# Pacing of the sync engine's input loads and the place of the result stores in its slot order

A Trainium2 kernel in raw Bass, reviewed for correctness before it was run.

## The reference

~~~python
import numpy as np
import jax
import jax.numpy as jnp
def _softmax(x, axis=-1):
    return jax.nn.softmax(x, axis=axis)
def _gelu(x):
    return jax.nn.gelu(x, approximate=True)
def _silu(x):
    return jax.nn.silu(x)
def _sigmoid(x):
    return jax.nn.sigmoid(x)
def _layernorm(x, axis=-1, eps=1e-5):
    m = jnp.mean(x, axis=axis, keepdims=True)
    v = jnp.var(x, axis=axis, keepdims=True)
    return (x - m) / jnp.sqrt(v + eps)
def _scatter_add(tgt, idx, src, axis=0):
    return tgt.at[idx].add(src)
def _segment_sum(src, seg, n):
    return jax.ops.segment_sum(src, seg, n)
kernel_name = 'mk_vit_tower_cls_d1_tok_img256_3e24b0'
def setup_inputs(seed: int = 0):
    np.random.seed(seed)
    _w = jnp.asarray
    def _rec_inputs():
        import jax
        import jax.numpy as jnp
        _rk = jax.random.key(seed)
        x = (-0.000125008 + 0.999885 * jax.random.normal(jax.random.fold_in(_rk, 1), (32, 256, 64, 64), jnp.float32))
        cls_tok = 0.02 * jax.random.normal(jax.random.fold_in(_rk, 5), (1, 1, 256), jnp.float32)
        return x, cls_tok
    x, cls_tok = _rec_inputs()
    def _L0_tok_setup():
        import jax, jax.numpy as jnp
        import numpy as np
        B, C, H, W = (32, 256, 64, 64)
        STRIDE, HEADS = (4, 8)
        def _ln(x, w, b):
            mu = x.mean(-1, keepdims=True)
            var = ((x - mu) ** 2).mean(-1, keepdims=True)
            return (x - mu) * jax.lax.rsqrt(var + 1e-05) * w + b
        key = jax.random.key(seed)
        ks = jax.random.split(key, 4)
        return {'features': jax.random.normal(ks[0], (B, C, H, W), dtype=jnp.float32), 'ln_q_w': jnp.ones((C,), jnp.float32), 'ln_q_b': jnp.zeros((C,), jnp.float32), 'Wq': jax.random.normal(ks[1], (C, C), dtype=jnp.float32) * 0.02, 'ln_kv_w': jnp.ones((C,), jnp.float32), 'ln_kv_b': jnp.zeros((C,), jnp.float32), 'Wkv': jax.random.normal(ks[2], (2 * C, C), dtype=jnp.float32) * 0.02, 'proj_w': jax.random.normal(ks[3], (C, C), dtype=jnp.float32) * 0.02, 'proj_b': jnp.zeros((C,), jnp.float32), 'conv_stride': STRIDE, 'num_heads': HEADS}
    _L0_tok_all = _L0_tok_setup()
    _L0_tok_in = {k: v for k, v in _L0_tok_all.items() if k in ('ln_q_w', 'ln_q_b', 'Wq', 'ln_kv_w', 'ln_kv_b', 'Wkv', 'proj_w', 'proj_b', )}
    del _L0_tok_all
    def _L0_attn_setup():
        import jax, jax.numpy as jnp
        import numpy as np
        SEQ, BATCH, IN, HID = (2048, 64, 256, 256)
        key = jax.random.key(seed)
        k1, k2, k3, k4, k5 = jax.random.split(key, 5)
        s = 1.0 / np.sqrt(HID)
        return {'x_in': jax.random.normal(k1, (SEQ, BATCH, IN), dtype=jnp.float32), 'W_ih': jax.random.uniform(k2, (HID, IN), jnp.float32, -s, s), 'W_hh': jax.random.uniform(k3, (HID, HID), jnp.float32, -s, s), 'b_ih': jax.random.uniform(k4, (HID,), jnp.float32, -s, s), 'b_hh': jax.random.uniform(k5, (HID,), jnp.float32, -s, s)}
    _L0_attn_all = _L0_attn_setup()
    _L0_attn_in = {k: v for k, v in _L0_attn_all.items() if k in ('W_ih', 'W_hh', 'b_ih', 'b_hh', )}
    del _L0_attn_all
    def _L0_ffn_setup():
        import jax, jax.numpy as jnp
        import numpy as np
        NUM_EXPERTS = 8
        TOP_K = 2
        B, S, D = (8, 8192, 256)
        def _moe(tokens, router_w, w1, b1, w2, b2):
            N = tokens.shape[0]
            E = router_w.shape[0]
            logits = tokens.astype(jnp.float32) @ router_w.astype(jnp.float32).T
            probs = jax.nn.softmax(logits, axis=-1)
            rw, re = jax.lax.top_k(probs, TOP_K)
            if TOP_K > 1:
                rw = rw / jnp.maximum(rw.sum(-1, keepdims=True), 1e-12)
            rw = rw.astype(tokens.dtype)
            combine = jnp.zeros((N, E), tokens.dtype).at[jnp.arange(N)[:, None], re].set(rw)
            out = tokens
            for e in range(E):
                h = jax.nn.gelu(tokens @ w1[e] + b1[e], approximate=False)
                y = h @ w2[e] + b2[e]
                out = out + combine[:, e:e + 1] * y
            return out
        key = jax.random.key(seed)
        ks = jax.random.split(key, 4)
        scale = 1.0 / np.sqrt(D).astype(np.float32)
        return {'input_embeddings': jax.random.normal(ks[0], (B, S, D), jnp.float32), 'router_w': jax.random.normal(ks[1], (NUM_EXPERTS, D), jnp.float32) * scale, 'w1': jax.random.normal(ks[2], (NUM_EXPERTS, D, D), jnp.float32) * scale, 'b1': jnp.zeros((NUM_EXPERTS, D), jnp.float32), 'w2': jax.random.normal(ks[3], (NUM_EXPERTS, D, D), jnp.float32) * scale, 'b2': jnp.zeros((NUM_EXPERTS, D), jnp.float32)}
    _L0_ffn_all = _L0_ffn_setup()
    _L0_ffn_in = {k: v for k, v in _L0_ffn_all.items() if k in ('router_w', 'w1', 'b1', 'w2', 'b2', )}
    del _L0_ffn_all
    return {
        "x": x,
        "cls_tok": cls_tok,
        "L0_tok_ln_q_w": _L0_tok_in["ln_q_w"],
        "L0_tok_ln_q_b": _L0_tok_in["ln_q_b"],
        "L0_tok_Wq": _L0_tok_in["Wq"],
        "L0_tok_ln_kv_w": _L0_tok_in["ln_kv_w"],
        "L0_tok_ln_kv_b": _L0_tok_in["ln_kv_b"],
        "L0_tok_Wkv": _L0_tok_in["Wkv"],
        "L0_tok_proj_w": _L0_tok_in["proj_w"],
        "L0_tok_proj_b": _L0_tok_in["proj_b"],
        "L0_attn_W_ih": _L0_attn_in["W_ih"],
        "L0_attn_W_hh": _L0_attn_in["W_hh"],
        "L0_attn_b_ih": _L0_attn_in["b_ih"],
        "L0_attn_b_hh": _L0_attn_in["b_hh"],
        "L0_ffn_router_w": _L0_ffn_in["router_w"],
        "L0_ffn_w1": _L0_ffn_in["w1"],
        "L0_ffn_b1": _L0_ffn_in["b1"],
        "L0_ffn_w2": _L0_ffn_in["w2"],
        "L0_ffn_b2": _L0_ffn_in["b2"],
    }
def reference(x, cls_tok, L0_tok_ln_q_w, L0_tok_ln_q_b, L0_tok_Wq, L0_tok_ln_kv_w, L0_tok_ln_kv_b, L0_tok_Wkv, L0_tok_proj_w, L0_tok_proj_b, L0_attn_W_ih, L0_attn_W_hh, L0_attn_b_ih, L0_attn_b_hh, L0_ffn_router_w, L0_ffn_w1, L0_ffn_b1, L0_ffn_w2, L0_ffn_b2):
    import jax
    import jax.numpy as jnp
    def _L0_tok_ref(features, ln_q_w, ln_q_b, Wq, ln_kv_w, ln_kv_b, Wkv, proj_w, proj_b, conv_stride, num_heads):
        import jax, jax.numpy as jnp
        import numpy as np
        B, C, H, W = (32, 256, 64, 64)
        STRIDE, HEADS = (4, 8)
        def _ln(x, w, b):
            mu = x.mean(-1, keepdims=True)
            var = ((x - mu) ** 2).mean(-1, keepdims=True)
            return (x - mu) * jax.lax.rsqrt(var + 1e-05) * w + b
        s = conv_stride
        b, c, hh, ww = features.shape
        h, w = (hh // s, ww // s)
        hw, n, d = (h * w, s * s, c // num_heads)
        scale = c ** (-0.5)
        x = features.reshape(b, c, h, s, w, s)
        reduce_feats = x.mean((3, 5)).reshape(b, c, hw).transpose(0, 2, 1)
        unf = x.transpose(0, 1, 2, 4, 3, 5).reshape(b, c, hw, n).transpose(0, 2, 3, 1)
        q = _ln(reduce_feats, ln_q_w, ln_q_b) @ Wq.T
        q = q.reshape(b, hw, num_heads, d).transpose(0, 2, 1, 3)
        kv = _ln(unf, ln_kv_w, ln_kv_b) @ Wkv.T
        kv = kv.reshape(b, hw, n, 2, num_heads, d).transpose(3, 0, 4, 1, 2, 5)
        k, v = (kv[0], kv[1])
        attn = jax.nn.softmax(jnp.einsum('bhpd,bhpnd->bhpn', q * scale, k), axis=-1)
        aggre = jnp.einsum('bhpn,bhpnd->bhpd', attn, v)
        aggre = aggre.transpose(0, 2, 1, 3).reshape(b, hw, c)
        return reduce_feats + aggre @ proj_w.T + proj_b
    def _L0_attn_ref(x_in, W_ih, W_hh, b_ih, b_hh):
        import jax, jax.numpy as jnp
        import numpy as np
        SEQ, BATCH, IN, HID = (2048, 64, 256, 256)
        xp = jnp.einsum('tbi,hi->tbh', x_in, W_ih) + b_ih + b_hh
        h0 = jnp.zeros((x_in.shape[1], W_hh.shape[0]), dtype=x_in.dtype)
        def step(h, xp_t):
            h_new = jnp.tanh(xp_t + h @ W_hh.T)
            return (h_new, h_new)
        _, hiddens = jax.lax.scan(step, h0, xp)
        return hiddens
    def _L0_ffn_ref(input_embeddings, router_w, w1, b1, w2, b2):
        import jax, jax.numpy as jnp
        import numpy as np
        NUM_EXPERTS = 8
        TOP_K = 2
        B, S, D = (8, 8192, 256)
        def _moe(tokens, router_w, w1, b1, w2, b2):
            N = tokens.shape[0]
            E = router_w.shape[0]
            logits = tokens.astype(jnp.float32) @ router_w.astype(jnp.float32).T
            probs = jax.nn.softmax(logits, axis=-1)
            rw, re = jax.lax.top_k(probs, TOP_K)
            if TOP_K > 1:
                rw = rw / jnp.maximum(rw.sum(-1, keepdims=True), 1e-12)
            rw = rw.astype(tokens.dtype)
            combine = jnp.zeros((N, E), tokens.dtype).at[jnp.arange(N)[:, None], re].set(rw)
            out = tokens
            for e in range(E):
                h = jax.nn.gelu(tokens @ w1[e] + b1[e], approximate=False)
                y = h @ w2[e] + b2[e]
                out = out + combine[:, e:e + 1] * y
            return out
        b, s, d = input_embeddings.shape
        tokens = input_embeddings.reshape(b * s, d)
        return _moe(tokens, router_w, w1, b1, w2, b2).reshape(b, s, d)
    h = _L0_tok_ref(x, L0_tok_ln_q_w, L0_tok_ln_q_b, L0_tok_Wq, L0_tok_ln_kv_w, L0_tok_ln_kv_b, L0_tok_Wkv, L0_tok_proj_w, L0_tok_proj_b, 4, 8)
    h = jnp.concatenate([jnp.broadcast_to(cls_tok, (h.shape[0], 1, h.shape[2])), h], axis=1)
    h = h + _L0_attn_ref(_layernorm(h, axis=-1), L0_attn_W_ih, L0_attn_W_hh, L0_attn_b_ih, L0_attn_b_hh)
    h = h + _L0_ffn_ref(_layernorm(h, axis=-1), L0_ffn_router_w, L0_ffn_w1, L0_ffn_b1, L0_ffn_w2, L0_ffn_b2)
    return h
_drawn_inputs = setup_inputs
def setup_inputs(seed=0):
    import zlib
    import numpy as np
    out = dict(_drawn_inputs(seed))
    spreads = {'L0_tok_ln_q_w': (1.0, 0.6),
     'L0_tok_ln_q_b': (0.0, 2.0),
     'L0_tok_ln_kv_w': (1.0, 0.2),
     'L0_tok_ln_kv_b': (0.0, 0.1),
     'L0_tok_proj_b': (0.0, 0.1),
     'L0_ffn_b1': (0.0, 0.1),
     'L0_ffn_b2': (0.0, 0.1)}
    factors = {'L0_tok_Wq': 3.915}
    for name, (base, spread) in spreads.items():
        noise = np.random.default_rng([zlib.crc32(name.encode()), seed]).standard_normal(out[name].shape)
        drawn = base * np.exp(spread * noise) if base else spread * noise
        out[name] = jnp.asarray(drawn.astype(out[name].dtype))
    for name, factor in factors.items():
        out[name] = (out[name] * factor).astype(out[name].dtype)
    return out
~~~

## The kernel before

This version passed the check below.

Parts that the change does not touch are left out, as marked.

~~~python
from contextlib import ExitStack
import concourse.bass as bass
from concourse import mybir
P = 128
F32 = mybir.dt.float32
F16 = mybir.dt.float16
ALU = mybir.AluOpType
ACT = mybir.ActivationFunctionType
X = mybir.AxisListType.X
B, C, IMG, STRIDE = 32, 256, 64, 4
HEADS, E = 8, 8
NPIX = STRIDE * STRIDE
D = C // HEADS
CC = C // P
TOKS = (IMG // STRIDE) ** 2
UNITS = B * TOKS // P
HALVES = TOKS // P
GP = P // NPIX
G = P // GP
PIX = P * NPIX
XBUF = 4
TS = 4
SUB = TS * NPIX
SUBS = PIX // SUB
XPARTS = 4
WSC = 64.0
EPS = 1e-5
XC = 3
T_ALL = UNITS + 1
SIZES = [31, 23, 11]
GROUPS = range(len(SIZES))
FIRST = [sum(SIZES[:g]) for g in GROUPS]
WIDE = 2 * P
TILES = [(2 * P * n + E * (WIDE - 1)) // WIDE for n in SIZES]
TILES_ALL = sum(TILES)
NT, NMAX = max(TILES), max(SIZES)
RX = 2
XT, AHEAD = 8, 7
ROUND = 12582912.0
class Turn:
    width = 1
    def __init__(self, j, k):
        self.j, self.k = j, k
        self.two = k % 2
    def count(self, per, plus):
        return self.j * (self.width * per) + (self.k * per + plus)
class Unit(Turn):
    width = XBUF
    def __init__(self, j, k):
        super().__init__(j, k)
        self.x = k % XBUF
        self.c = k % XC
    def before(self, n=1):
        return Unit(self.j, self.k - n)
def wait(eng, sem, unit, per, plus):
    v = unit.count(per, plus)
    if isinstance(v, int) and v <= 0:
        return
    eng.wait_ge(sem, v)
def wait_all(eng, waits):
    values = [(sem, unit.count(per, plus)) for sem, unit, per, plus in waits]
    for _, v in values:
        eng.compute_val(v)
# ... lines 64 to 78 left out
def vit_tower(nc, xc_in, xp_in, cls_tok, ln_q_w, ln_q_b, wqT, ln_kv_w, ln_kv_w_col, ln_kv_b, wk, wvT, projT, proj_b,
              wihT, whhT, b_ih, b_hh, routerT, w1, b1, w2, b2, ident_in, spread_in, fold_in, pick_in, own_in, iota_in, tri_in, tile_in, before_in, out):
    base_dram = nc.dram_tensor("base_dram", [T_ALL, P, C], F32, kind="Internal").ap()
    rows_dram = nc.dram_tensor("rows_dram", [T_ALL, P, C], F32, kind="Internal").ap()
    xs_dram = [nc.dram_tensor(f"xs{g}_dram", [TILES[g] * WIDE, C], F32, kind="Internal").ap() for g in GROUPS]
    ys_dram = [nc.dram_tensor(f"ys{g}_dram", [TILES[g] * WIDE, C], F32, kind="Internal").ap() for g in GROUPS]
    ctx = ExitStack()
    with ctx:
        def sb(name, shape, dt=F32):
            return ctx.enter_context(nc.sbuf_tensor(name, shape, dt))
        def sem(name):
            return ctx.enter_context(nc.semaphore(name))
# ... lines 91 to 131 left out
        def sa(name, shape, dt=F32):
            return stage_a.enter_context(nc.sbuf_tensor(name, shape, dt))
# ... lines 134 to 140 left out
        lkv_w = sa("lkv_w", [P, CC])
        lkv_b = sa("lkv_b", [P, CC])
        qb_col = sa("qb_col", [P, CC])
        wq_s = sa("wq_s", [P, CC, C])
        wk_s = sa("wk_s", [P, CC, C])
        wv_s = sa("wv_s", [P, CC, C])
        pj_s = sa("pj_s", [P, CC, C])
        ih_s = sa("ih_s", [P, CC, C])
        hh_s = sa("hh_s", [P, CC, C])
        cvec = sa("cvec", [P, C])
        xc = [xc_kept] + [sa(f"xc{i}", [P, CC, PIX]) for i in range(1, XC)]
        xp = xp_kept + [sa(f"xp{i}", [P, G, C]) for i in range(2, XBUF)]
        rT = sa("rT", [P, C])
        rc = [sa(f"rc{i}", [P, C]) for i in range(XBUF)]
        qst = sa("qst", [P, 6])
        qmv = sa("qmv", [P, 2])
        q_ve = sa("q_ve", [P, 1])
        q_rs = sa("q_rs", [P, 1])
        rn = sa("rn", [P, C])
        rnT = sa("rnT", [P, CC, P])
        qT = sa("qT", [P, CC, P])
        u_s = [sa(f"u{i}", [P, CC, SUBS, HEADS, TS]) for i in range(2)]
        st = sa("st", [P, G // 2, 6])
        px_ve = sa("px_ve", [P, G])
        rs_px = sa("rs_px", [P, G])
        rs_wide = sa("rs_wide", [P, G, HEADS])
        rs_own = [sa(f"rs_own{i}", [P, G, TS]) for i in range(2)]
        rs_rep = sa("rs_rep", [P, P])
        sm = sa("sm", [P, SUBS // 4, SUB])
        sc = sa("sc", [P, GP, NPIX])
        mx = sa("mx", [P, GP])
        ex = sa("ex", [P, GP, NPIX])
        den = sa("den", [P, GP])
        rden = sa("rden", [P, GP])
        pr = sa("pr", [P, GP, NPIX])
        pd = sa("pd", [P, G, HEADS, TS])
        z_s = sa("z_s", [P, 2, 4, C])
        zT = sa("zT", [P, CC, HEADS, P])
        aT = sa("aT", [P, CC, P])
        h_s = [sa(f"h_s{i}", [P, C]) for i in range(2)]
        hst = sa("hst", [P, 6])
        hmv = sa("hmv", [P, 2])
        h_ve = sa("h_ve", [P, 1])
        h_rs = sa("h_rs", [P, 1])
        xn = sa("xn", [P, C])
        xnT = sa("xnT", [P, CC, P + 1])
        hT = [sa(f"hT{i}", [P, CC, P + 1]) for i in range(2)]
        zero = sa("zero", [P, C])
        xrow = [sa(f"xrow{i}", [P, C]) for i in range(RX)]
        pbank = [ctx.enter_context(nc.psum_tensor(f"bank{i}", [P, 512], F32)) for i in range(8)]
        FB, SB, AB, RB, BIG = pbank[0], pbank[1], pbank[2], pbank[3], pbank[4:8]
        names = """consts_in mem_set prep_pe prep_act prep_dve cls_pe cls_dve cls_pool w_ready
            rT_ps rT_done q_stat q_var q_ve_done q_rs_done rn_done rc_done rn_ps rnT_done q_ps qT_done u_ps u_done
            st_done px_ve_done px_done wide_done own_done rep_ps rep_done s_ps s_masked c_ps sc_done c_max c_sub ex_done
            p_sum p_rec p_done pt_ps pd_done z_ps z_done zt_ps zT_done a_ps aT_done pj_ps h_done h_stat h_var h_ve_done h_rs_done
            xn_done nt_ps xnT_done h_ps hT_done ht_ps h2_done clsH_done
            zero_set cls_turned e_stat e_var e_ve e_rs tok_done base_done et_ps tokT_done lg_ps lg_done
            tri_done ones_set route le_done oh_done rk_ps rk_done slots_done tab etab_done w_hi w_lo""".split()
        s = {n: sem(n) for n in names}
        xc_sem = [sem(f"xc{i}_in") for i in range(XC)]
        base_out = [sem(f"base{i}_out") for i in range(2)]
        row_out = [sem(f"row{i}_out") for i in range(2)]
        clear = [sem(f"rows{g}_clear") for g in GROUPS]
        xrow_in = [sem(f"xrow{i}_in") for i in range(RX)]
        sent = [sem(f"xrow{i}_sent") for i in range(RX)]
        w1_in, w2_in = sem("w1_in"), sem("w2_in")
        xp_sem = [sem(f"xp{i}_in") for i in range(XBUF)]
        stage = xc[2][:, :, :].rearrange("p c (h n) -> p (c h) n", n=C)
        raw_q, raw_v, sv, wk32, raw_wk = [stage[:, n * CC:(n + 1) * CC, :] for n in range(5)]
        vb_rep = stage[:, 11, :].rearrange("p (c n) -> p c n", n=P)
        vb_col, wk_sum, wk_mean = stage[:, 12, 0:CC], stage[:, 12, 8:8 + CC], stage[:, 12, 16:16 + CC]
        cst, cmv, cve, crs = [stage[0:B, 13, a:b] for a, b in ((0, 6), (8, 10), (12, 13), (16, 17))]
        cxn = stage[0:B, 14, :]
        lkv_w_row = stage[:, 15, :]
        tri32 = stage[:, 10, 0:P]
        stage_b = xc[1][:, :, :].rearrange("p c (h n) -> p (c h) n", n=C)
        projb_row = stage_b[:, 0, :]
        avg = stage_b[:, 1, 0:P]
        w1_in_s = xc[1][:, :, :].rearrange("p c n -> p (c n)").rearrange("p (e c n) -> p e c n", e=E, c=CC)
        w2_in_s = xc[2][:, :, :].rearrange("p c n -> p (c n)").rearrange("p (e c n) -> p e c n", e=E, c=CC)
        NCONST = 25
        tokens = ExitStack()
        block = tokens.enter_context(nc.Block())
        def unit_number(eng, u, ahead=0):
            n = u.j * XBUF + (u.k + ahead)
            return n if isinstance(n, int) else eng.snap(n, min_val=0, max_val=UNITS - 1)
        def wait_xc(eng, u):
            eng.wait_ge(xc_sem[u.c], XPARTS * 16 * (u.k // XC + 1))
        def wait_xp(eng, u):
            eng.wait_ge(xp_sem[u.x], XPARTS * (u.j * 16 + (u.k // XBUF + 1) * 16))
        def load_xc(sp, i, n):
            for q in range(XPARTS):
                c, h = q // 2, q % 2 * (PIX // 2)
                sp.dma_start(xc[i][:, c, h:h + PIX // 2], xc_in[n, :, c, h:h + PIX // 2]).then_inc(xc_sem[i], 16)
        def load_xp(sp, i, n):
            for q in range(XPARTS):
                g = slice(q * G // XPARTS, (q + 1) * G // XPARTS)
                sp.dma_start(xp[i][:, g, :], xp_in[n, :, g, :]).then_inc(xp_sem[i], 16)
        def route_stats(dve, t):
            dve.wait_ge(s["h2_done"], t + 1)
            dve.bn_stats(est[:, :], h2[t % 2][:, :]).then_inc(s["e_stat"], 1)
            dve.wait_ge(s["e_stat"], t + 1)
            dve.memset(held[:, :], 0.0)
            dve.bn_aggr(emv[:, :], est[:, :]).then_inc(s["e_var"], 1)
            dve.wait_ge(s["e_var"], t + 1)
            dve.tensor_scalar(eve[:, :], emv[:, 1:2], EPS, None, ALU.add).then_inc(s["e_ve"], 1)
        def route_norm(dve, t):
            dve.wait_ge(s["e_rs"], t + 1)
            if t >= 2:
                dve.wait_ge(s["base_done"], t - 1)
                dve.wait_ge(row_out[t % 2], 16 * (t // 2))
                dve.wait_ge(s["et_ps"], t - 1)
            dve.tensor_scalar(tok[t % 2][:, :], h2[t % 2][:, :], emv[:, 0:1], ers[:, 0:1], ALU.subtract,
                              ALU.mult).then_inc(s["tok_done"], 1)
        def cls_out(dve, bank):
            dve.wait_ge(s["cls_turned"], 1)
            dve.wait_ge(base_out[0], 16 * UNITS // 2)
            dve.tensor_tensor(h2[0][0:B, :], bank[0:B, 0:C], cls_row[:, :], ALU.add).then_inc(s["h2_done"], 1)
        def route_scale(pool, t):
            pool.wait_ge(s["e_ve"], t + 1)
            pool.tensor_tensor(ers[:, :], eve[:, :], half_neg[:, 0:1], ALU.pow).then_inc(s["e_rs"], 1)
        def route_base(pool, t):
            pool.wait_ge(s["tok_done"], t + 1)
            pool.tensor_tensor(h2[t % 2][:, :], h2[t % 2][:, :], tok[t % 2][:, :], ALU.add).then_inc(s["base_done"], 1)
        def turn_tok(pe, t, bank):
            pe.wait_ge(s["tok_done"], t + 1)
            if t == UNITS - 1:
                pe.wait_ge(s["h2_done"], T_ALL)
            if t >= UNITS - 1:
                pe.wait_ge(s["lg_done"], t)
            if t + 4 < UNITS:
                pe.wait_ge(s["qT_done"], 2 * (t + 5))
            for c in range(CC):
                last = pe.transpose(bank[:, c * P:(c + 1) * P], tok[t % 2][:, c * P:(c + 1) * P], ident[:, :])
            last.then_inc(s["et_ps"], 1)
        def logits(pe, t, bank):
            pe.wait_ge(s["tokT_done"], t + 1)
            for c in range(CC):
                last = pe.matmul(bank[:, 256:256 + E], tokT[:, c, :], rw_s[:, c, :], start=(c == 0), stop=(c == CC - 1))
            last.then_inc(s["lg_ps"], 1)
        def turn_cls(pe, bank):
            pe.wait_ge(s["clsH_done"], B)
            pe.wait_ge(s["h2_done"], UNITS)
            for c in range(CC):
                last = pe.transpose(bank[0:B, c * P:(c + 1) * P], clsH[:, c, :], ident[:, :])
            last.then_inc(s["cls_turned"], 1)
        def route_turned(act, t, bank):
            act.wait_ge(s["et_ps"], t + 1)
            act.wait_ge(s["lg_ps"], t)
            act.activation(tokT[:, :, :].rearrange("p c t -> p (c t)"), bank[:, 0:C], ACT.Copy).then_inc(s["tokT_done"], 1)
        def route_logits(act, t, bank):
            act.wait_ge(s["lg_ps"], t + 1)
            act.activation(lg_all[:, t, :], bank[:, 256:256 + E], ACT.Copy).then_inc(s["lg_done"], 1)
        def keep_base(sp, t):
            sp.wait_ge(s["base_done"], t + 1)
            sp.dma_start(base_dram[t], h2[t % 2][:, :]).then_inc(base_out[t % 2], 16)
        def keep_row(sp, t):
            sp.wait_ge(s["tok_done"], t + 1)
            sp.dma_start(rows_dram[t], tok[t % 2][:, :]).then_inc(row_out[t % 2], 16)
        x_in = xp_sem + xc_sem + [sem(f"x{i}_in") for i in range(XT - XBUF - XC)]
        x_before = [XPARTS * 16 * len(range(i, UNITS, XBUF)) for i in range(XBUF)]
        x_before += [XPARTS * 16 * len(range(i, UNITS, XC)) for i in range(XC)] + [0] * (XT - XBUF - XC)
        def load_tile(sp, g, j, k):
            src = xs_dram[g][j * WIDE:(j + 1) * WIDE, :].rearrange("(p i) c -> p i c", i=2)
            sp.dma_start(xt[k % XT], src).then_inc(x_in[k % XT], 16)
        def row_ready(eng, t):
            for p in range(2):
                eng.wait_ge(row_out[p], 16 * len(range(p, FIRST[group_of(t)] + SIZES[group_of(t)], 2)))
        def load_row(sp, t, xrow=xrow, xrow_in=xrow_in, sent=sent, first=0):
            i, n = (t - first) % len(xrow), (t - first) // len(xrow)
            if n > 0:
                sp.wait_ge(sent[i], 32 * n)
            row_ready(sp, t)
            sp.dma_start(xrow[i][:, :], rows_dram[t]).then_inc(xrow_in[i], 16)
        def scatter(pool, t, xrow=xrow, xrow_in=xrow_in, sent=sent, first=0):
            g = group_of(t)
            i, q = (t - first) % len(xrow), (t - first) // len(xrow)
            n = B if t == UNITS else P
            pool.wait_ge(s["slots_done"], g + 1)
            pool.wait_ge(clear[g], 16 * ((2 * TILES[g] + 2) // 3))
            pool.wait_ge(xrow_in[i], 16 * (q + 1))
            for k in range(2):
                pool.indirect_dma_start(xs_dram[g], bass.IndirectOffsetOnAxis(ap=slot_u[k][0:n, t:t + 1], axis=0),
                                        xrow[i][0:n, :], None).then_inc(sent[i], 16)
        def chain_views(g):
            n = SIZES[g]
            S = {k: chain_s[:, i, 0:n * E].rearrange("p (t e) -> p t e", e=E)
                 for i, k in enumerate("ls le pb eq cand oh1 oh2".split())}
            S["p2"], S["rk"] = S["ls"], S["le"]
            T = {k: v[:, 0:n] for k, v in tiny.items()}
# ... lines 331 to 392 left out
                step(dve.tensor_tensor(gate[1][:, a:b], T["m2"], T["mrec"], ALU.mult))
            if part == 5:
                dve.wait_ge(s["rk_done"], g + 1)
                step(dve.tensor_scalar(cnt["ke"][:, :], ranks_s[:, n * E:(n + 1) * E], 1.0 / WIDE, 0.5 - 0.5 / WIDE,
                                       ALU.mult, ALU.add))
                step(dve.tensor_scalar(cnt["kr"][:, :], cnt["ke"][:, :], ROUND, None, ALU.add))
                step(dve.tensor_scalar(cnt["kf"][:, :], cnt["kr"][:, :], -ROUND, None, ALU.add))
                step(dve.tensor_tensor(offm[:, :, :], cnt["kf"][:, :].unsqueeze(1).to_broadcast([P, E, E]), before8[:, :, :], ALU.mult))
                step(dve.tensor_reduce(cnt["off"][:, :], offm[:, :, :], X, ALU.add))
                step(dve.tensor_scalar(cnt["offw"][:, :], cnt["off"][:, :], float(WIDE), None, ALU.mult))
            if part == 6:
                step(dve.tensor_tensor(S["rk"], ranks_s[:, 0:n * E].rearrange("p (t e) -> p t e", e=E),
                                       cnt["offw"][:, :].unsqueeze(1).to_broadcast([P, n, E]), ALU.add))
                for k in range(2):
                    step(dve.tensor_tensor(S["cand"], S[f"oh{k + 1}"], S["rk"], ALU.mult))
                    step(dve.tensor_reduce(T[f"s{k + 1}"], S["cand"], X, ALU.add))
                step(dve.tensor_copy(slot_u[0][:, a:b], T["s1"]))
                dve.tensor_copy(slot_u[1][:, a:b], T["s2"]).then_inc(s["slots_done"], 1)
            assert done[0] == ROUTE * g + PARTS[part + 1], (part, done[0] - ROUTE * g)
            if part == 7:
                experts_of(dve, g)
        PARTS = [0, 2, 8, 14, 19, 21, 27, 33, 33]
        ROUTE = PARTS[-1]
        def experts_of(dve, g):
            n = TILES[g]
            ge = chain_s[:, 0:3, :].rearrange("p a n -> p (a n)")[:, 0:n * E].rearrange("p (t e) -> p t e", e=E)
            dve.tensor_tensor(cnt["upto"][:, :], cnt["off"][:, :], cnt["kf"][:, :], ALU.add).then_inc(s["tab"], 1)
            dve.wait_ge(s["tab"], 4 * g + 1)
            dve.tensor_tensor(ge, tile_no[:, 0:n].unsqueeze(2).to_broadcast([P, n, E]),
                              cnt["upto"][:, :].unsqueeze(1).to_broadcast([P, n, E]), ALU.is_ge).then_inc(s["tab"], 1)
            dve.wait_ge(s["tab"], 4 * g + 2)
            dve.tensor_reduce(ef[:, 0:n], ge, X, ALU.add).then_inc(s["tab"], 1)
            dve.wait_ge(s["tab"], 4 * g + 3)
            dve.tensor_scalar(ec[:, 0:n], ef[:, 0:n], E - 1.0, None, ALU.min).then_inc(s["tab"], 1)
            dve.wait_ge(s["tab"], 4 * g + 4)
            dve.tensor_copy(etab[g][:, :], ec[:, 0:n]).then_inc(s["etab_done"], 1)
        @block.sync
        def _(sp):
            row_of = lambda a, n: a.partition_broadcast(n)
            loads = [(ident[:, :], ident_in), (spread[:, :], spread_in), (fold[:, :], fold_in),
                     (pick[:, :], pick_in), (own[:, :], own_in),
                     (lq_w[:, :], ln_q_w), (lq_b[:, :], ln_q_b),
                     (lkv_w[:, :], ln_kv_w_col), (lkv_b[:, :], ln_kv_b),
                     (bih_c[:, :], b_ih), (bhh_c[:, :], b_hh),
                     (projb_row, row_of(proj_b, P)), (lkv_w_row, row_of(ln_kv_w, P)),
                     (cls_row[:, :], row_of(cls_tok, B)),
                     (raw_q, wqT.rearrange("(c p) n -> p c n", p=P)),
                     (raw_v, wvT.rearrange("(c p) n -> p c n", p=P)),
                     (raw_wk, wk.rearrange("(m p) n -> p m n", p=P)),
                     (pj_s[:, :, :], projT.rearrange("(c p) n -> p c n", p=P)),
                     (ih_s[:, :, :], wihT.rearrange("(c p) n -> p c n", p=P)),
                     (hh_s[:, :, :], whhT.rearrange("(c p) n -> p c n", p=P)),
                     (rw_s[:, :, :], routerT.rearrange("(c p) e -> p c e", p=P)),
                     (iota8[:, :], iota_in), (tri32, tri_in), (tile_no[:, :], tile_in[:, 0:NT]),
                     (before8[:, :, :], before_in.rearrange("p (a b) -> p a b", b=E))]
            assert len(loads) == NCONST
            for dst, src in loads:
                sp.dma_start(dst, src).then_inc(s["consts_in"], 16)
            sp.dma_start(b1_s[:, :, :], b1.rearrange("p (e c) -> p e c", e=E)).then_inc(s["consts_in"], 16)
            load_xp(sp, 0, 0)
            load_xc(sp, 0, 0)
            load_xp(sp, 1, 1)
            sp.wait_ge(s["w_ready"], 2)
            load_xc(sp, 1, 1)
            load_xp(sp, 2, 2)
            load_xc(sp, 2, 2)
            load_xp(sp, 3, 3)
            pieces = [(g, q, min(q + 3, 2 * TILES[g])) for g in GROUPS for q in range(0, 2 * TILES[g], 3)]
            sp.wait_ge(s["zero_set"], 1)
            def clear_rows(sp, n):
                g, q, e = pieces[n]
                sp.dma_start(xs_dram[g][q * P:e * P, :].rearrange("(k p) r -> p k r", p=P),
                             zero[:, :].unsqueeze(1).to_broadcast([P, e - q, C])).then_inc(clear[g], 16)
            def slot(sp, u, front, mid, back, end, late):
                v, t = u.before(), u.k - 4
                if mid and 0 <= u.k - 2 < len(pieces):
                    clear_rows(sp, u.k - 2)
                for q in scatter_now(u.k):
                    load_row(sp, q)
                if mid and v.k + XC < UNITS:
                    wait(sp, s["s_ps"], v, 1, 1)
                    load_xc(sp, v.c, v.k + XC)
                if u.k == UNITS - 1:
                    sp.wait_ge(s["s_ps"], UNITS - 2)
                    for e in range(E):
                        sp.dma_start(w1_in_s[:, e, :, :], w1[e].rearrange("(c p) n -> p c n", p=P)).then_inc(w1_in, 16)
                if u.k == UNITS:
                    sp.wait_ge(s["s_ps"], UNITS - 1)
                    for e in range(E):
                        sp.dma_start(w2_in_s[:, e, :, :], w2[e].rearrange("(c p) n -> p c n", p=P)).then_inc(w2_in, 16)
                if mid and v.k + XBUF < UNITS:
                    wait(sp, s["z_ps"], v, 2, 2)
                    load_xp(sp, v.x, v.k + XBUF)
                if u.k == UNITS + 2:
                    sp.wait_ge(s["s_ps"], UNITS)
                    for q in range(RX):
                        sp.wait_ge(sent[q], 32 * len(range(q, SIZES[0], RX)))
                    for k in range(AHEAD):
                        load_tile(sp, 0, k, k)
                if late:
                    keep_base(sp, t)
                    keep_row(sp, t)
            over_slots(sp, slot)
        @block.gpsimd
        def _(pool):
            pool.memset(zero[:, :], 0.0).then_inc(s["zero_set"], 1)
            pool.memset(ones16[:, :], 1.0).then_inc(s["ones_set"], 1)
            pool.memset(avg, 1.0 / C).then_inc(s["mem_set"], 1)
            pool.memset(half_neg[:, :], -0.5).then_inc(s["mem_set"], 1)
            for i in range(2):
                pool.memset(hT[i][:, :, :], 0.0).then_inc(s["mem_set"], 1)
            pool.memset(xnT[:, :, :], 0.0).then_inc(s["mem_set"], 1)
            pool.memset(ones[:, :], 1.0).then_inc(s["mem_set"], 1)
            pool.wait_ge(s["mem_set"], 6)
            pool.wait_ge(s["cls_dve"], 3)
            pool.tensor_tensor(crs, cve, half_neg[0:B, 0:1], ALU.pow).then_inc(s["cls_pool"], 1)
            def mean_scale(pool, u):
                wait(pool, s["q_ve_done"], u, 1, 1)
                pool.tensor_tensor(q_rs[:, :], q_ve[:, :], half_neg[:, 0:1], ALU.pow).then_inc(s["q_rs_done"], 1)
            def mean_base(pool, u):
                wait(pool, s["rT_done"], u, 1, 1)
                if isinstance(u.j, int) and u.j * XBUF + u.k == 0:
                    pool.wait_ge(s["w_ready"], 2)
                wait(pool, s["h_done"], u, 1, -3)
                pool.tensor_tensor(rc[u.x][:, :], rT[:, :], cvec[:, :], ALU.add).then_inc(s["rc_done"], 1)
            def pixel_scale(pool, u):
                wait(pool, s["px_ve_done"], u, 1, 1)
                wait(pool, s["own_done"], u, 1, 0)
                wait(pool, s["wide_done"], u, 1, 0)
                pool.tensor_tensor(rs_px[:, :], px_ve[:, :], half_neg[:, :], ALU.pow).then_inc(s["px_done"], 1)
                wait(pool, s["px_done"], u, 1, 1)
                wait(pool, s["rep_ps"], u, 1, 0)
                pool.tensor_tensor(rs_wide[:, :, :], rs_px[:, :].unsqueeze(2).to_broadcast([P, G, HEADS]),
                                   ones[:, :].unsqueeze(1).to_broadcast([P, G, HEADS]), ALU.mult).then_inc(s["wide_done"], 1)
                wait(pool, s["pd_done"], u, 1, -1)
                pool.tensor_tensor(rs_own[u.two][:, :, :], rs_px[:, :].unsqueeze(2).to_broadcast([P, G, TS]),
                                   own[:, :].unsqueeze(1).to_broadcast([P, G, TS]), ALU.mult).then_inc(s["own_done"], 1)
            def token_scale(pool, w):
                wait(pool, s["h_ve_done"], w, 1, 1)
                pool.tensor_tensor(h_rs[:, :], h_ve[:, :], half_neg[:, 0:1], ALU.pow).then_inc(s["h_rs_done"], 1)
            def keep_cls(pool, z):
                wait(pool, s["hT_done"], z, 2, 2)
                b = z.j * HALVES + z.k // HALVES
                pool.tensor_copy(clsH[:, :, bass.ds(b, 1)], hT[0][:, :, P:P + 1]).then_inc(s["clsH_done"], 1)
            def slot(pool, u, front, mid, back, end, late):
                w, z = u.before(2), u.before(3)
                if front:
                    mean_scale(pool, u)
                    mean_base(pool, u)
                if late:
                    route_scale(pool, u.k - 4)
                if front:
                    pixel_scale(pool, u)
                if back:
                    token_scale(pool, w)
                if end and z.two == 0:
                    keep_cls(pool, z)
                if late:
                    route_base(pool, u.k - 4)
                for t in scatter_now(u.k):
                    scatter(pool, t)
            over_slots(pool, slot)
        @block.scalar
        def _(act):
            act.wait_ge(s["consts_in"], 16 * (NCONST + 1))
            act.wait_ge(s["mem_set"], 6)
            for m in range(CC):
                act.activation(rnn_b[:, m:m + 1], bih_c[:, m:m + 1], ACT.Identity, bias=bhh_c[:, m:m + 1]).then_inc(s["prep_act"], 1)
            act.wait_ge(s["prep_pe"], 2)
            act.activation(vb_col, FB[:, 0:CC], ACT.Copy).then_inc(s["prep_act"], 1)
            act.activation(qb_col[:, :], FB[:, 8:8 + CC], ACT.Copy).then_inc(s["prep_act"], 1)
            act.wait_ge(s["cls_pe"], 1)
            act.activation(xnT[:, :, P:P + 1], SB[:, 0:CC * B].rearrange("p (c b) -> p c b", b=B)[:, :, 0:1],
                           ACT.Copy).then_inc(s["w_ready"], 1)
            def mean_out(act, u):
                wait(act, s["rT_ps"], u, 1, 1)
                wait(act, s["rc_done"], u, 1, 0)
                wait(act, s["rn_done"], u, 1, 0)
                act.activation(rT[:, :], FB[:, 0:C], ACT.Copy).then_inc(s["rT_done"], 1)
            def rn_out(act, u):
                wait(act, s["rn_ps"], u, 1, 1)
                act.activation(rnT[:, :, :].rearrange("p c t -> p (c t)"), FB[:, 0:C], ACT.Copy).then_inc(s["rnT_done"], 1)
            def q_out(act, u):
                wait(act, s["q_ps"], u, 1, 1)
                for m in range(CC):
                    act.activation(qT[:, m, :], FB[:, m * P:(m + 1) * P], ACT.Identity, bias=qb_col[:, m:m + 1]).then_inc(s["qT_done"], 1)
            def u_out(act, u):
                wait(act, s["u_ps"], u, 1, 1)
                wait(act, s["s_ps"], u, 1, -1)
                uv = u_s[u.two][:, :, :, :, :].rearrange("p c g (m k) t -> p k m (c g) t", k=4)
                for k in range(4):
                    act.activation(uv[:, k, :, :, :], BIG[k][:, :].rearrange("p (m a t) -> p m a t", m=CC, t=TS),
# ... lines 585 to 620 left out
            def weights_high(act, k):
# ... lines 622 to 628 left out
                for e in range(k % 2 * 4, k % 2 * 4 + 4):
                    act.activation(dst[:, e, :, :], src[:, e, :, :], ACT.Copy, scale=WSC).then_inc(s["w_hi"], 1)
            def slot(act, u, front, mid, back, end, late):
                v, w, z = u.before(), u.before(2), u.before(3)
                if front:
# ... lines 634 to 651 left out
                if front:
                    u_out(act, u)
                if late:
                    route_turned(act, u.k - 4, FB)
                if end:
                    hidden(act, z)
                if late:
                    route_logits(act, u.k - 4, FB)
                if mid:
# ... lines 661 to 674 left out
        def _(pe):
# ... lines 676 to 818 left out
            def turn_h(pe, z):
# ... lines 820 to 822 left out
                last.then_inc(s["ht_ps"], 1)
            def slot(pe, u, front, mid, back, end, late):
                v, w, z = u.before(), u.before(2), u.before(3)
                if front:
# ... lines 827 to 850 left out
                if mid:
                    turn_p(pe, v)
                if late:
                    turn_tok(pe, u.k - 4, FB)
                if end:
# ... lines 856 to 859 left out
                if end:
                    turn_h(pe, z)
                if late:
                    logits(pe, u.k - 4, FB)
                for g, part in pieces_now(u.k):
# ... lines 865 to 874 left out
        def _(dve):
# ... lines 876 to 978 left out
            def weights_low(dve, k):
                src, hi, lo = (w1_in_s, w1h, w1l) if k < 2 else (w2_in_s, w2h, w2l)
                for e in range(k % 2 * 4, k % 2 * 4 + 4):
                    dve.wait_ge(s["w_hi"], 4 * k + e % 4 + 1)
                    dve.scalar_tensor_tensor(lo[:, e, :, :], src[:, e, :, :], WSC, hi[:, e, :, :], ALU.mult,
                                             ALU.subtract).then_inc(s["w_lo"], 1)
            def slot(dve, u, front, mid, back, end, late):
                v, w, z = u.before(), u.before(2), u.before(3)
                if front:
# ... lines 988 to 990 left out
                    mean_norm(dve, u)
                if late:
                    route_stats(dve, u.k - 4)
                if mid:
                    unmask(dve, v)
                if end:
                    token_norm(dve, z)
                if late:
                    route_norm(dve, u.k - 4)
                if front:
# ... lines 1001 to 1024 left out
        N = TILES_ALL
        BEFORE = [sum(TILES[:g]) for g in GROUPS]
# ... lines 1027 to 1046 left out
        ga_in = sent + [sem(f"e_ga{i}_in") for i in range(RF - RX)]
        ga_before = [32 * len(range(q, SIZES[0], RX)) for q in range(RX)] + [0] * (RF - RX)
        hb_in = [sem(f"e_hb{i}_in") for i in range(RF)]
        out_done = clear + xrow_in + [w1_in, w2_in, s["consts_in"]]
        out_before = [16 * ((2 * TILES[g] + 2) // 3) for g in GROUPS]
        out_before += [16 * len(range(q, SIZES[0], RX)) for q in range(RX)] + [16 * E, 16 * E, 16 * (NCONST + 1)]
        def tile_of(k):
            g = [g for g in GROUPS if BEFORE[g] <= k][-1]
# ... lines 1055 to 1064 left out
        LATE = range(len(final_step), T_ALL)
# ... lines 1066 to 1071 left out
        def _(sp):
            def load_x(sp, k):
                g, j = tile_of(k)
                if j == 0 and g > 0:
                    for q in range(RX2):
                        sp.wait_ge(sent2[q], 32 * len(range(q, FIRST[g] + SIZES[g] - SIZES[0], RX2)))
                if k >= XT:
                    sp.wait_ge(s["tt_ps"], k - XT + 1)
# ... lines 1080 to 1095 left out
            for k in range(N + 1):
# ... lines 1097 to 1100 left out
                if k in (3, 5):
                    keep_row(sp, UNITS - 1 + (k - 3) // 2)
                    keep_base(sp, UNITS - 1 + (k - 3) // 2)
                for t in finals_at(k, -4):
                    load_base(sp, t)
# ... lines 1106 to 1115 left out
            for q in range(RF):
                sp.wait_ge(out_done[q], out_before[q] + 16 * len(range(q, T_ALL, RF)))
        @block2.gpsimd
        def _(pool):
            def gather(pool, t):
                g = group_of(t)
                n, q = rows_of(t), t % RF
                if t == FIRST[g]:
                    for i in range(YS):
                        pool.wait_ge(y_out[i], 16 * len(range(i, BEFORE[g] + TILES[g], YS)))
                if t >= RF:
                    pool.wait_ge(s["f_done"], t - RF + 1)
# ... lines 1128 to 1143 left out
        def _(act):
# ... lines 1145 to 1165 left out
            for k in range(-4, N):
# ... lines 1167 to 1174 left out
                if piece_at(k) == 0:
                    route_exp(act, len(SIZES) - 1)
                if piece_at(k) == 4:
                    ranks_out(act, len(SIZES) - 1, RK)
        @block2.tensor
        def _(pe):
# ... lines 1181 to 1225 left out
            for k in range(-4, N):
# ... lines 1227 to 1236 left out
                if piece_at(k) == 4:
                    route_ranks(pe, len(SIZES) - 1, RK)
                if k >= 0:
                    second(pe, k, chosen.pop(k))
# ... lines 1241 to 1243 left out
        def _(dve):
# ... lines 1245 to 1276 left out
            for k in range(-4, N + 1):
# ... lines 1278 to 1289 left out
                if piece_at(k) is not None:
                    route_piece(dve, len(SIZES) - 1, piece_at(k))
                for t in finals_at(k, 0):
                    final(dve, t)
# ... lines 1294 to 1296 left out
def kernel(x, cls_tok, L0_tok_ln_q_w, L0_tok_ln_q_b, L0_tok_Wq, L0_tok_ln_kv_w, L0_tok_ln_kv_b, L0_tok_Wkv,
# ... lines 1298 to 1310 left out
    arrays = {
# ... lines 1312 to 1325 left out
        "iota_in": np.tile(np.arange(E, dtype=np.float32) - E, (P, 1)),
        "tri_in": (pix[:, None] < pix[None, :]).astype(np.float32),
        "tile_in": np.tile(np.arange(P, dtype=np.float32), (P, 1)),
        "before_in": np.tile((np.arange(E)[None, :] < np.arange(E)[:, None]).astype(np.float32).reshape(-1), (P, 1)),
# ... lines 1330 to 1332 left out
    args = [nc.dram_tensor(k, v.shape, mb.dt.from_np(v.dtype), kind="ExternalInput").ap() for k, v in arrays.items()]
    out = nc.dram_tensor("tower_out", (B, TOKS + 1, C), mb.dt.from_np(np.dtype("float32")), kind="ExternalOutput").ap()
# ... lines 1335 to 1338 left out
~~~

## The change

The sync engine streams each unit's `xc` and `xp` images in four parts, and these large loads can crowd out the small stores of finished tokens. The change keeps at most three image parts in flight: before each part it waits for the part issued three before it, using the semaphores the loads already raise. It also issues `keep_base` and `keep_row` before the slot's `load_xp`, so that stores no longer queue behind the next image. Data, layouts and arithmetic stay as they were.

~~~diff
--- before.py
+++ after.py
@@ -227,14 +227,21 @@
         def wait_xc(eng, u):
             eng.wait_ge(xc_sem[u.c], XPARTS * 16 * (u.k // XC + 1))
         def wait_xp(eng, u):
             eng.wait_ge(xp_sem[u.x], XPARTS * (u.j * 16 + (u.k // XBUF + 1) * 16))
+        given = []
+        def pace(sp, sem_in, count):
+            if len(given) >= 3:
+                sp.wait_ge(*given[-3])
+            given.append((sem_in, 16 * count))
         def load_xc(sp, i, n):
             for q in range(XPARTS):
+                pace(sp, xc_sem[i], XPARTS * (n // XC) + q + 1)
                 c, h = q // 2, q % 2 * (PIX // 2)
                 sp.dma_start(xc[i][:, c, h:h + PIX // 2], xc_in[n, :, c, h:h + PIX // 2]).then_inc(xc_sem[i], 16)
         def load_xp(sp, i, n):
             for q in range(XPARTS):
+                pace(sp, xp_sem[i], XPARTS * (n // XBUF) + q + 1)
                 g = slice(q * G // XPARTS, (q + 1) * G // XPARTS)
                 sp.dma_start(xp[i][:, g, :], xp_in[n, :, g, :]).then_inc(xp_sem[i], 16)
         def route_stats(dve, t):
             dve.wait_ge(s["h2_done"], t + 1)
@@ -479,8 +486,11 @@
                 if u.k == UNITS:
                     sp.wait_ge(s["s_ps"], UNITS - 1)
                     for e in range(E):
                         sp.dma_start(w2_in_s[:, e, :, :], w2[e].rearrange("(c p) n -> p c n", p=P)).then_inc(w2_in, 16)
+                if late:
+                    keep_base(sp, t)
+                    keep_row(sp, t)
                 if mid and v.k + XBUF < UNITS:
                     wait(sp, s["z_ps"], v, 2, 2)
                     load_xp(sp, v.x, v.k + XBUF)
                 if u.k == UNITS + 2:
@@ -488,11 +498,8 @@
                     for q in range(RX):
                         sp.wait_ge(sent[q], 32 * len(range(q, SIZES[0], RX)))
                     for k in range(AHEAD):
                         load_tile(sp, 0, k, k)
-                if late:
-                    keep_base(sp, t)
-                    keep_row(sp, t)
             over_slots(sp, slot)
         @block.gpsimd
         def _(pool):
             pool.memset(zero[:, :], 0.0).then_inc(s["zero_set"], 1)
~~~

## The check

The check is the build for the chip, then a run in the instruction-level simulator with its race detector on. The run must end, and the outputs must be finite and agree with the reference within bounds. The ways it can end:

A. it passes
B. a data race: two accesses to the same memory (SBUF, PSUM or DRAM) that nothing orders, a PSUM bank conflict among them
C. a semaphore race: a wait that different increments can meet, or an increment or clear that is not ordered with a wait and can change what the wait sees
D. deadlock or hang: instructions wait on each other for ever, whether the build finds the cycle, the simulator stops, or the run times out
E. NaN or inf turns up in an output or on the way
F. wrong values: finite, but they differ from the reference by more than the check allows
G. a read of memory that was never written or still holds another tile's data, or an access out of bounds
H. the build refuses the kernel: no space, an operand or instruction that the hardware rules do not allow, or a check of the builder such as low-precision accumulation
I. the chip stops the program with an error

## The review, before the run

**Store order.** `keep_base` and `keep_row` still wait on `base_done` and `tok_done` at `t + 1`, so their reads of `h2` and `tok` are ordered as before. `load_row` precedes them in the slot in both versions. Safe.

**Deadlock.** In slot k the `load_xp` now sits behind `base_done` for t = k-4. That load fetches unit k+3, and the shown chain to `base_done` needs nothing later than unit k (`turn_tok` waits `qT_done` at `2 * (t + 5)`, which is unit k). At `UNITS + 2` the `load_tile` calls follow the stores, and no store needs those tiles. A pacing wait names only a load already issued by the same engine. No cycle found.

**Buffer reuse.** `load_xc` still follows the `s_ps` wait and `load_xp` the `z_ps` wait. The initial loads into `xc[1]` and `xc[2]` still follow `w_ready`. Consumers still wait for all four parts: `XPARTS * 16 * (u.k // XC + 1)` in `wait_xc`, and the like in `wait_xp`. No data race found.

**Count arithmetic.** Slot `i` is always `n % XC` or `n % XBUF`, and slots are unrolled with integer indices. Part q of load n therefore brings its semaphore to `16 * (XPARTS * (n // XC) + q + 1)` if parts finish in order. The totals are right: 64 per load. The tile loads that reuse these semaphores start at slot `UNITS + 2`. The last paced load is unit 63, issued by slot 60, so they do not mix.

**What each pacing wait identifies.** This place deserves the least trust. All four parts of a load raise one semaphore by 16. Take the first call, `load_xp(sp, 0, 0)`:
- Parts 0, 1 and 2 are issued with no wait, because `len(given) < 3`.
- Before part 3, `sp.wait_ge(*given[-3])` waits for `xp_sem[0] >= 16`, meant as "part 0 has landed".
- Three DMAs are in flight on `xp_sem[0]`. Part 1, part 2 or a mixture of their engines' increments can supply those 16.

The pattern continues. Before part 0 of the next load, the wait is for 32 on the previous semaphore while its parts 2 and 3 may be in flight. Before part 1 the wait is for 48 with part 3 in flight. Before part 2 it is for 64, the full total, which is unambiguous. So three of every four pacing waits can be met by different increments.

Issue order from one engine does not repair this. The Trainium skill, "DMA: Bandwidth & Descriptors", says completion is not FIFO per issuing engine. It also says that two in-flight DMAs sharing a semaphore can satisfy an intermediate threshold before the earlier one has landed.

The version before avoids such waits in the code shown. Parts of one load are awaited only in total. Stores alternate between two `base_out` and two `row_out` semaphores. Tiles get `XT` separate semaphores. The prep wait on `consts_in` counts all `NCONST + 1` loads, including `b1_s`, which shares that semaphore.

No buffer is protected by the pacing wait, so values should be right even when the wrong part meets it. A detector that looks only at memory ordering would let it through. One that also checks whether a wait has a unique set of increments would stop at the first `load_xp`, before any useful work.

**Other places.** The tensor shapes, dtypes, PSUM use and numerics are untouched. `given` is appended to only while the sync program is emitted. The pacing wait values stay below 1,500, and the unchanged consumers already wait at the same totals.

The fix would be one semaphore per in-flight part, or pacing only on whole-load totals.

Chances: A 22%, B 2%, C 71%, D 2%, E 0%, F 1%, G 1%, H 1%, I 0%.

Forecast: C.

## The result

The version failed with a semaphore race.

~~~text
SemaphoreRace: SP (I-82) waits for semaphore $202 xp0_in >= 16, which can be met by SP (I-78) (incremented it to 16) and also by SP (I-80) (incremented it to 48): on hardware the wait may pass after either.
~~~

## The repair

A later version passed the same check. Against the failing version:

~~~diff
--- before.py
+++ after.py
@@ -223,30 +223,30 @@
         block = tokens.enter_context(nc.Block())
         def unit_number(eng, u, ahead=0):
             n = u.j * XBUF + (u.k + ahead)
             return n if isinstance(n, int) else eng.snap(n, min_val=0, max_val=UNITS - 1)
         def wait_xc(eng, u):
             eng.wait_ge(xc_sem[u.c], XPARTS * 16 * (u.k // XC + 1))
         def wait_xp(eng, u):
             eng.wait_ge(xp_sem[u.x], XPARTS * (u.j * 16 + (u.k // XBUF + 1) * 16))
         given = []
-        def pace(sp, sem_in, count):
-            if len(given) >= 3:
-                sp.wait_ge(*given[-3])
-            given.append((sem_in, 16 * count))
+        def in_turn(sp, landed, count):
+            if given:
+                sp.wait_ge(*given[-1])
+            given.append((landed, 16 * XPARTS * count))
         def load_xc(sp, i, n):
+            in_turn(sp, xc_sem[i], n // XC + 1)
             for q in range(XPARTS):
-                pace(sp, xc_sem[i], XPARTS * (n // XC) + q + 1)
                 c, h = q // 2, q % 2 * (PIX // 2)
                 sp.dma_start(xc[i][:, c, h:h + PIX // 2], xc_in[n, :, c, h:h + PIX // 2]).then_inc(xc_sem[i], 16)
         def load_xp(sp, i, n):
+            in_turn(sp, xp_sem[i], n // XBUF + 1)
             for q in range(XPARTS):
-                pace(sp, xp_sem[i], XPARTS * (n // XBUF) + q + 1)
                 g = slice(q * G // XPARTS, (q + 1) * G // XPARTS)
                 sp.dma_start(xp[i][:, g, :], xp_in[n, :, g, :]).then_inc(xp_sem[i], 16)
         def route_stats(dve, t):
             dve.wait_ge(s["h2_done"], t + 1)
             dve.bn_stats(est[:, :], h2[t % 2][:, :]).then_inc(s["e_stat"], 1)
             dve.wait_ge(s["e_stat"], t + 1)
             dve.memset(held[:, :], 0.0)
             dve.bn_aggr(emv[:, :], est[:, :]).then_inc(s["e_var"], 1)
             dve.wait_ge(s["e_var"], t + 1)
@@ -267,19 +267,19 @@
             pool.wait_ge(s["e_ve"], t + 1)
             pool.tensor_tensor(ers[:, :], eve[:, :], half_neg[:, 0:1], ALU.pow).then_inc(s["e_rs"], 1)
         def route_base(pool, t):
             pool.wait_ge(s["tok_done"], t + 1)
             pool.tensor_tensor(h2[t % 2][:, :], h2[t % 2][:, :], tok[t % 2][:, :], ALU.add).then_inc(s["base_done"], 1)
         def turn_tok(pe, t, bank):
             pe.wait_ge(s["tok_done"], t + 1)
             if t == UNITS - 1:
                 pe.wait_ge(s["h2_done"], T_ALL)
-            if t >= UNITS - 1:
+            if t + 4 >= UNITS:
                 pe.wait_ge(s["lg_done"], t)
             if t + 4 < UNITS:
                 pe.wait_ge(s["qT_done"], 2 * (t + 5))
             for c in range(CC):
                 last = pe.transpose(bank[:, c * P:(c + 1) * P], tok[t % 2][:, c * P:(c + 1) * P], ident[:, :])
             last.then_inc(s["et_ps"], 1)
         def logits(pe, t, bank):
             pe.wait_ge(s["tokT_done"], t + 1)
             for c in range(CC):
~~~

## Which parts matter

Each of these was run through the same check:

- only the part of the repair at lines 276 to 276 (from `if t >= UNITS - 1:`) of the failing version: failed with a semaphore race, as before
- the repair without its part at lines 276 to 276 (from `if t >= UNITS - 1:`) of the failing version: passed the check

## Why

**The fault.** Three lines make it together:
- `sp.wait_ge(*given[-3])` in `pace`;
- the per-part target `XPARTS * (n // XBUF) + q + 1`;
- `.then_inc(xp_sem[i], 16)` on every part of a load.

All four parts of one load raise one semaphore. The pacing wait tries to single out one part by an intermediate count.

**The arithmetic.** The first paced call is `load_xp(sp, 0, 0)`, on `xp_sem[0]`, which the tool calls `xp0_in`.
- Parts 0, 1 and 2 are issued with no pacing wait, because `given` has fewer than three entries before each. They append the targets 16, 32 and 48.
- Before part 3, `given[-3]` is the first entry, so SP waits for `xp0_in >= 16`.
- This is the only wait for 16 on that semaphore. The next load on `xp_sem[0]` has n = 4, and its first target is 16 * 5 = 80.

So the reported wait, I-82, is the one before part 3 of the first load. By their counts, I-78 ("incremented it to 16") is part 0 and I-80 ("incremented it to 48") is part 2. No wait orders part 0's increments before part 2's. An increment of 16 from either could satisfy the wait. Issue order on SP does not settle it, because the Trainium skill's page "DMA: Bandwidth & Descriptors" says completion is not FIFO per issuing engine.

By the same count, the waits for 32 and 48 carry the fault into the start of the next load, and every later load repeats it. Only the wait for the full total of a load is unambiguous. The run reported the first wait only.

**What the repair does.** `in_turn` replaces `pace`. It is called once per load, before the four parts. It waits on `given[-1]`, the previous load, with the target `16 * XPARTS * count`. At that moment all four parts of the previous load have been issued, and no later load on that semaphore has. The count reaches the target only when every part has added its 16. No other set of increments can meet the wait, so this cures the race and does not merely silence it.

The pacing changes with it. Up to four parts of one load may be in flight, and the next load starts only when the previous one has landed. What that costs in time is not shown.

**What does not matter.** The edit in `turn_tok`, from `t >= UNITS - 1` to `t + 4 >= UNITS`, adds an `lg_done` wait for t = 60, 61 and 62. Run alone, it failed as before. The repair without it passed. It has nothing to do with this failure. The earlier placement of `keep_base` and `keep_row` is also not the cause, since the repair leaves it in place.

**Not settled.** The message does not say why it names part 2 and leaves out part 1, whose increment brings the count to 32. No run tried one semaphore per in-flight part (not run).

## On a chip

The wait could pass early on a chip: the skill's DMA page says an intermediate value does not tell which bytes have landed, and that two transfers in flight on one semaphore can fill a threshold together. In the code shown the pacing wait guards no buffer, and `wait_xp` and `wait_xc` still wait for whole-load totals, so the harm would be more parts in flight than intended and not wrong data. No chip run is shown.

## The review in hindsight

The review chose the right letter and named the exact wait. The deciding step was to write out `given` for the first call: three parts unwaited, then a wait for 16 with "Three DMAs are in flight on `xp_sem[0]`". It then refused to let issue order stand in for completion order. It also saw that a wait guarding no buffer can still be reported, and one of its two suggested fixes, "pacing only on whole-load totals", is the one the repair uses.

One detail is wrong. It says the last paced load is "issued by slot 60". That holds for `load_xp`, where `v.k + XBUF` is 63 at slot 60. For `load_xc`, `v.k + XC` is 63 at slot 61. The conclusion drawn from it stands, since the tile loads start at slot 66.

## What to carry to other kernels

When a change adds a wait on a semaphore that several DMAs already raise, list which of them can be in flight at that wait. If the target is less than the total of everything issued on the semaphore so far, a later transfer's increments can meet it, unless something already orders the earlier transfers' completion before the later ones start. The passing version waits for the full total, at a point where no later load on that semaphore has been issued; check both conditions. A wait meant only for pacing needs this check too: here it guarded no buffer and the check still refused it.
